# A change to a kernel

A Trainium2 kernel in raw Bass. Each change is traced through the code before it is run; then its result is given, and at the end why.

## The inputs

From the reference program:

~~~python
kernel_name = 'mk_lm_tower_d2_tok_ids2048_r4_48239a'
~~~

The reference program's inputs, by name, type and shape:

~~~text
x: int32 [8, 256]
L0_tok_Wq: float32 [4, 512, 128]
L0_tok_Wk: float32 [4, 512, 128]
L0_attn_Wr: float32 [2048, 512]
L0_attn_Wk: float32 [2048, 512]
L0_attn_Wv: float32 [2048, 512]
L0_attn_Wo: float32 [512, 2048]
L0_attn_time_decay: float32 [16, 128]
L0_attn_time_first: float32 [16, 128]
L0_attn_time_mix_k: float32 [1, 1, 512]
L0_attn_time_mix_v: float32 [1, 1, 512]
L0_attn_time_mix_r: float32 [1, 1, 512]
L0_ffn_w1: float32 [2048, 512]
L0_ffn_b1: float32 [2048]
L0_ffn_w2: float32 [512, 2048]
L0_ffn_b2: float32 [512]
L1_attn_Wq: float32 [512, 2048]
L1_attn_Wk: float32 [512, 2048]
L1_attn_Wv: float32 [512, 2048]
L1_attn_Wo: float32 [2048, 512]
L1_ffn_lut: float32 [16]
L1_ffn_gate_idx: int32 [1376, 512]
L1_ffn_up_idx: int32 [1376, 512]
L1_ffn_down_idx: int32 [512, 1376]
~~~

## The kernel

This version passes the check below. Parts that the changes do not touch are left out, as marked.

~~~python
from contextlib import ExitStack
import concourse.bass as bass
from concourse import mybir
ALU = mybir.AluOpType
ACT = mybir.ActivationFunctionType
AX = mybir.AxisListType
F32 = mybir.dt.float32
F16 = mybir.dt.float16
BF16 = mybir.dt.bfloat16
I32 = mybir.dt.int32
I16 = mybir.dt.int16
P = 128
B, S, D = 8, 256, 512
KT = D // P
NTOK = B * S
NT = NTOK // P
CH = 512
NC = NTOK // CH
TPC = CH // P
LAYERS = 4
# ... lines 21 to 23 left out
PW = 2048
# ... lines 25 to 35 left out
WORK = 7430
# ... lines 37 to 40 left out
GDEC_BLOCKS = GDEC_COLS // DEC
RW_PIECES = 2 * R_GROUPS
# ... lines 43 to 49 stand in the diff
C_MR, C_MK, C_MV, C_DECAY, C_FIRST, C_B1, C_LUT = 0, 4, 8, 12, 28, 44, 60
N_PAR = 76
K_ID, K_MASK, K_IOTA, K_ROW, K_PET, K_PE = 0, 128, 256, 260, 772, 1796
N_CONST = K_PE + 2 * D
PASSES = ((0, 0), (0, 1), (1, 0))
def build(nc, a):
    with ExitStack() as ctx:
        def sb(name, shape, dt):
            return ctx.enter_context(nc.sbuf_tensor(name, shape, dt))
        def sem(name):
            return ctx.enter_context(nc.semaphore(name))
        h = sb("h", [P, NT, D], F32)
        planes = sb("planes", [P, 6, KT * NTOK], F16)
        wa = sb("wa", [P, 16384], F16)
        stg = sb("stg", [P, 2, PW], F32)
        ident = sb("ident", [P, P], F32)
# ... lines 66 to 72 left out
        rstd = sb("rstd", [P, NT], F32)
# ... lines 74 to 78 left out
        rinv = sb("rinv", [P, 4], F32)
        work = sb("work", [P, WORK], F32)
# ... lines 81 to 86 stand in the diff
            return work[:, at:at + n // 2].bitcast(F16)
        def act_T(plane):
            return planes[:, plane, :].rearrange("p (k t) -> p k t", k=KT)
        tokT = [act_T(0), act_T(1)]
        def encR(half_, tt):
            at = (tt % TPC) * NTOK + (tt // TPC) * CH
            return planes[:, 2 + half_, at:at + D]
        h_flat = h.rearrange("p t d -> p (t d)")
        qs = [w16(i * 256, CH) for i in range(2)]
        ks = [w16(512 + i * 256, CH) for i in range(2)]
        prob = w32(1024, 768)
        pT = [w16(1792 + i * 384, 768) for i in range(2)]
        prob16 = [w16(1024 + i * 384, 768) for i in range(2)]
        prob_all = w16(1024, 1536)
        pT_all = w16(1792, 1536).rearrange("p (n q) -> p n q", n=12)
# ... lines 102 to 119 stand in the diff
            "pt_ps", "pt_hi", "pt_lo"))
        q_ps, k_ps, q_hi, k_hi, q_split, k_split = (sem(x) for x in (
            "q_ps", "k_ps", "q_hi", "k_hi", "q_split", "k_split"))
        scored, masked, row_max, exps, inv_sum, probs = (sem(x) for x in (
            "scored", "masked", "row_max", "exps", "inv_sum", "probs"))
        pT_ps, pT_hi, pT_split = (sem(x) for x in (
            "pT_ps", "pT_hi", "pT_split"))
        prob_hi, prob_lo, pT_in = (sem(x) for x in (
# ... lines 128 to 134 stand in the diff
            "mix_tmp", "mix_y", "mix_hi", "mix_lo"))
        r_ps, k2_ps, v_ps = (sem(x) for x in (
            "r_ps", "k2_ps", "v_ps"))
        r_sb, k_sb, kv_sb, scan_done, s_sb, o32_sb, o_hi, o_lo = (sem(x) for x in (
            "r_sb", "k_sb", "kv_sb", "scan_done", "s_sb", "o32_sb", "o_hi", "o_lo"))
        rw_hi, rw_lo, rw_out, rw_acc = (sem(x) for x in (
            "rw_hi", "rw_lo", "rw_out", "rw_acc"))
        rw_stored = [sem(f"rw_stored{i}") for i in range(2)]
        rw32_in = [sem(f"rw32_in{i}") for i in range(2)]
        rw_in = [sem(f"rw_in{i}") for i in range(4)]
        wo_ps, wo_acc = (sem(x) for x in (
            "wo_ps", "wo_acc"))
        idx_in, dec_out = (sem(x) for x in (
            "idx_in", "dec_out"))
        gidx_in, gdec_mask, gdec_leaf, gdec_done = (sem(x) for x in (
            "gidx_in", "gdec_mask", "gdec_leaf", "gdec_done"))
        gsplit, gfree = (sem(x) for x in (
            "gsplit", "gfree"))
        h_ps, g32, g_hi, g_lo, ff_out, ff_bank, ff_acc = (sem(x) for x in (
            "h_ps", "g32", "g_hi", "g_lo", "ff_out", "ff_bank", "ff_acc"))
        mv_ps, mv_hi, mv_lo, mo_ps, mo_hi, mo_lo, mw_ps, mw_acc = (sem(x) for x in (
            "mv_ps", "mv_hi", "mv_lo", "mo_ps", "mo_hi", "mo_lo", "mw_ps", "mw_acc"))
        ga_ps, up_ps, silu_sb, prod_sb, gl_hi, gl_lo = (sem(x) for x in (
            "ga_ps", "up_ps", "silu_sb", "prod_sb", "gl_hi", "gl_lo"))
        out_sem, tick = (sem(x) for x in (
            "out_sem", "tick"))
        te, ve, se, ge = nc.tensor, nc.vector, nc.scalar, nc.gpsimd
# ... lines 162 to 172 left out
        def pe_project(u, bank, done, w, x, between=None):
            for kt in range(KT):
                if kt == 1 and between is not None:
                    between()
                for n, (i, j) in enumerate(PASSES):
                    mm = te.matmul(ps[:, bank, :], w(i, kt), x(j, kt), start=(kt == 0 and n == 0),
                                   stop=(kt == KT - 1 and n == 2))
            mm.then_inc(done, 1)
# ... lines 181 to 215 left out
        def dve_max(dve, u):
            dve.wait_ge(scored, u + 1)
            mask = causal.rearrange("p (b k) -> p b k", b=1).to_broadcast([P, 2, P])
            for x in (ps[:, 2, 0:S].rearrange("p (b k) -> p b k", b=2), ps[:, 3, :].rearrange("p (b k) -> p b k", b=2)[:, :, P:S]):
                ins = ve.tensor_tensor(x, x, mask, ALU.add)
# ... lines 221 to 242 left out
        def dve_norm16(dve, u):
# ... lines 244 to 253 left out
            ve.tensor_tensor(out[:, :, P:384], ps[:, 3, :].rearrange("p (b k) -> p b k", b=2),
                             w[:, 1, :].rearrange("p (b k) -> p b k", k=1).to_broadcast([P, 2, S]), ALU.mult).then_inc(prob_hi, 1)
            dve.wait_ge(prob_hi, n + 1)
            for b in range(2):
# ... lines 258 to 260 left out
                ins = ve.scalar_tensor_tensor(prob16[1][:, at + P:at + 384], ps[:, 3, b * S:b * S + S], rinv[:, 2 + b:3 + b],
                                              prob16[0][:, at + P:at + 384], ALU.mult, ALU.subtract)
            ins.then_inc(prob_lo, 1)
# ... lines 264 to 269 left out
        def act_pT(act, u):
            act.wait_ge(pT_ps, nth(*TOK[u], (1, 2, 3)))
            se.activation(pT[0].rearrange("p (b k) -> p b k", b=2), pT_view(u), ACT.Copy).then_inc(pT_hi, 1)
        def dve_pT(dve, u):
            dve.wait_ge(pT_hi, nth(*TOK[u], (1, 2, 3)))
            ve.tensor_tensor(pT[1].rearrange("p (b k) -> p b k", b=2), pT_view(u),
                             pT[0].rearrange("p (b k) -> p b k", b=2), ALU.subtract).then_inc(pT_split, 1)
        TOK = [(0, 0), (0, 1), (1, 0), (0, 2), (1, 1), (2, 0), (0, 3), (1, 2), (3, 0), (2, 1), (1, 3), (2, 2), (3, 1), (2, 3), (3, 2), (3, 3)]
        def nth(l, c, layers):
            return sum(x in layers for x, _ in TOK[:TOK.index((l, c)) + 1])
        OUT_AT = [TOK.index((LAYERS - 1, c)) + 1 for c in range(NC)]
# ... lines 281 to 287 stand in the diff
        def chunk_rows(half_, c, which):
            return p_turn(half_, c, which).rearrange("p (b k) -> p b k", b=2)
        def sp_turn(sp, c, src, done):
            for half_ in range(2):
                sp.dma_start_transpose(p_turn(half_, c, 1 - src).rearrange("p (n q) -> p n q", n=6), p_turn(half_, c, src)).then_inc(done, 16)
        def sp_p1(sp, u):
            sp.wait_ge(probs, u + 1)
            sp_turn(sp, TOK[u][1], 0, p1T_in[TOK[u][1]])
        def sp_pr(sp, u):
            sp.wait_ge(pt_lo, nth(*TOK[u], (1, 2, 3)))
            sp_turn(sp, TOK[u][1], 1, pr_in[TOK[u][1]])
        def dve_norm_rows(dve, u):
# ... lines 300 to 308 left out
            ve.tensor_tensor(out[:, :, P:384], ps[:, 3, :].rearrange("p (b k) -> p b k", b=2),
                             w[:, 1, :].rearrange("p (b k) -> p b k", k=1).to_broadcast([P, 2, S]), ALU.mult).then_inc(p1_hi, 1)
            dve.wait_ge(p1_hi, nth(0, c, (0,)))
            for b in range(2):
                ve.scalar_tensor_tensor(low[:, b, 0:P], ps[:, 2, b * P:b * P + P], rinv[:, b:b + 1],
                                        out[:, b, 0:P], ALU.mult, ALU.subtract)
                ins = ve.scalar_tensor_tensor(low[:, b, P:384], ps[:, 3, b * S:b * S + S], rinv[:, 2 + b:3 + b],
                                              out[:, b, P:384], ALU.mult, ALU.subtract)
            ins.then_inc(probs, 1)
        def tok_dve_norm(dve, u):
            if TOK[u][0] == 0:
                dve_norm_rows(dve, u)
            else:
                dve_norm(dve, u)
        def p_rows(half_, c, b):
# ... lines 324 to 354 stand in the diff
                        te.matmul(ps[:, q, b * S:b * S + S], ew_tile(l, i, c * TPC + 2 * b)[:, q * P:q * P + P],
                                  p_cols(j, c, b)[:, 0:S], start=(n == 0), stop=False)
                    for n, (i, j) in enumerate(PASSES):
# ... lines 358 to 388 stand in the diff
            if l == 1:
                pe.wait_ge(probs, TOK.index((0, c)) + 1)
            else:
                pe.wait_ge(pr_in[c], 32 * (l - 1))
            for b in range(2):
                at, t0 = ps[:, 4 + b, :], b * 384
                for n, (x, y) in enumerate(PASSES):
                    te.matmul(at[:, 0:S], p_rows(x, c, b)[:, 0:P], pT[y][:, t0:t0 + S], start=(n == 0), stop=False)
                for n, (x, y) in enumerate(PASSES):
                    te.matmul(at[:, P:S], p_rows(x, c, b)[:, P:S], pT[y][:, t0 + S:t0 + 384], start=False, stop=(n == 2))
                for n, (x, y) in enumerate(PASSES):
                    mm = te.matmul(at[:, S:384], p_rows(x, c, b)[:, S:384], pT[y][:, t0 + S:t0 + 384], start=(n == 0), stop=(n == 2))
            mm.then_inc(pt_ps, 1)
        TOK_OUT = [1, 3, 0, 2]
        TO_BANK = [(6, 7, 3, 6), (6, 7, 3, 6), (6, 7, 0, 1), (6, 7, 4, 5)]
        def tok_out(pe, c, tiles=range(TPC)):
# ... lines 405 to 414 stand in the diff
                b, late = i // 2, i % 2
                if c < 2 and n == 2:
                    pe.wait_ge(probs, u + 1)
                if c < 2 and n == 3:
                    pe.wait_ge(to_free, TPC * c + 1)
                if c == 3 and n < 2:
                    pe.wait_ge(to_free, 2 * TPC + n + 1)
# ... lines 422 to 456 left out
        def sp_ln(sp, f, c, j):
            e = 16 * f + 4 * c + j
            tt = c * TPC + j
            sp.wait_ge(ln_lo16, 4 * TURNED.index((f, c)) + j + 1)
            dst = planes[:, 0:2, :].rearrange("p a (k t) -> p (a k) t", k=KT)[:, :, tt * P:tt * P + P]
# ... lines 462 to 465 left out
        def ln_dve_chunk(dve, f, c, chain):
            for j in range(TPC):
                ins = ve.bn_stats(stat[:, j, :], h[:, c * TPC + j, :])
            chain(ins)
            ln_dve_rstd(dve, f, c, chain)
        def ln_dve_rstd(dve, f, c, chain):
            for j in range(TPC):
                ins = ve.bn_aggr(mv[:, c * TPC + j, :], stat[:, j, :])
# ... lines 474 to 479 left out
        def ln_dve_x(dve, f, c, j):
            e = 16 * f + 4 * c + j
            tt = c * TPC + j
# ... lines 483 to 498 left out
        def ln_act(act, f, c, j):
            e = 16 * f + 4 * c + j
            tt = c * TPC + j
# ... lines 502 to 509 left out
            src = ln_bank(e).rearrange("p (k t) -> p k t", k=KT)
            se.activation(tokT[0][:, :, tt * P:tt * P + P], src, ACT.Copy).then_inc(ln_hi, 1)
        def ln_dve_lo(dve, f, c, j):
            e = 16 * f + 4 * c + j
            tt = c * TPC + j
# ... lines 515 to 519 left out
            src = ln_bank(e).rearrange("p (k t) -> p k t", k=KT)
# ... lines 521 to 530 left out
        def out_tile(pe, n, bank, pairs, banks=2):
# ... lines 532 to 568 left out
        def rw_part(q, piece, i, x):
            if RW_SLOT[q] < 2:
                at = (8192 if RW_SLOT[q] == 0 else 0) + piece * 2 * PW + i * PW + x * 1024
                return wa[:, at:at + 1024]
            return planes[:, 2 * RW_SLOT[q] - 2 + piece, (2 * i + x) * NTOK + CH:(2 * i + x) * NTOK + 3 * CH]
        def rw_w(q, what, i, kt, m):
            at = kt * RG * P + m * P
            return rw_part(q, what // 2, i, what % 2)[:, at:at + P]
        def rw_wo(q, i, m):
# ... lines 578 to 584 stand in the diff
        def at_most(value, most):
            if isinstance(value, int):
# ... lines 587 to 658 left out
        def rw_dve(dve, c, n):
# ... lines 660 to 668 left out
            for b in range(2):
                ins = ve.tensor_tensor_scan(s_buf[:, b, 1:257], w, kv_buf[:, b, 1:257], 0.0, ALU.mult, ALU.add)
# ... lines 671 to 718 left out
        def dec_block(dve, i):
            k = [0]
            def done(ins, apart=False):
# ... lines 722 to 799 left out
        def split(pool, k, before, dst, nth, n=PW):
# ... lines 801 to 948 left out
        MU = LAYERS * NC
# ... lines 950 to 954 left out
        def mo_q(pe, p, s, j, which, between=None):
# ... lines 956 to 964 left out
        def mo_v(pe, p, s, j, bank=VB):
# ... lines 966 to 1050 left out
        def mo_act_v(act, p, s, j, bank=VB):
# ... lines 1052 to 1073 left out
        def mo_dve_v(dve, p, s, j, bank=VB):
# ... lines 1075 to 1077 left out
        def mo_dve_acc(dve, p, s, tt, bank=FB):
# ... lines 1079 to 1198 left out
        def mix_act_copy(act, f, c, j):
# ... lines 1200 to 1206 left out
            src = ln_bank(e).rearrange("p (k t) -> p k t", k=KT)
# ... lines 1208 to 1228 left out
        def mix_lo_dve(dve, e):
            dve.wait_ge(mix_hi, e + 1)
            ve.tensor_tensor(mix_dst(e, 1), mix_out(e), mix_dst(e, 0), ALU.subtract).then_inc(mix_lo, 1)
# ... lines 1232 to 1240 left out
        def mix_hi_act(act, e):
            act.wait_ge(mix_y, e + 1)
            se.activation(mix_dst(e, 0), mix_out(e), ACT.Copy).then_inc(mix_hi, 1)
# ... lines 1244 to 1246 left out
        def rw_split_act(act, j, parts=range(2)):
            act.wait_ge(rw_stored[j % 2], 16 * (j // 2 + 1))
            for x in parts:
                act.wait_ge(rw32_in[x], 16 * (j + 1))
                at = j % 2 * 2 * PW + x * RW_HALF
                se.activation(wa[:, at:at + RW_HALF], stg[:, 0, x * RW_HALF:x * RW_HALF + RW_HALF], ACT.Copy).then_inc(rw_hi, 1)
        def rw_split_pool(pool, j):
            at = j % 2 * 2 * PW
            for z in range(2):
                pool.wait_ge(rw_hi, 2 * j + z + 1)
# ... lines 1257 to 1304 stand in the diff
                    pe_transpose_probs(pe, u)
                else:
# ... lines 1307 to 1328 stand in the diff
            pe.wait_ge(abs_done, 2 * F_GROUPS)
            te.matmul(ps[:, 3, 0:8], ones, wsum[:, :], start=True, stop=True).then_inc(wsum_ps, 1)
            tok_out(pe, 2, (2, 3))
            tok_pt(pe, u)
            tok_out(pe, 3)
        def tok_act_out(act, c, tiles=range(TPC)):
# ... lines 1335 to 1355 stand in the diff
        def tok_act_pt(act, u):
# ... lines 1357 to 1363 stand in the diff
            for r in rows:
# ... lines 1365 to 1387 stand in the diff
                act_q(act, u + 1)
                act_k(act, u + 1)
                if u == MU - 3:
# ... lines 1391 to 1396 left out
                elif u in OUT_AT:
                    tok_act_out(act, OUT_AT.index(u))
# ... lines 1399 to 1411 stand in the diff
                if u in ABS_LATE:
# ... lines 1413 to 1418 stand in the diff
                if u == MU - 3:
                    mix_hi_act(act, 5)
            u = MU - 2
            tok_act_pT(act, u)
# ... lines 1423 to 1437 left out
            rw_split_act(act, u, (0,))
            rw_split_act(act, u, (1,))
# ... lines 1440 to 1471 stand in the diff
            if TOK[u][0] > 0:
                dve_pT(dve, u)
        def tok_dve_pt(dve, u):
# ... lines 1475 to 1520 stand in the diff
                if u == OUT_AT[0] + 1:
                    dve.wait_ge(row_lo, NT)
                    ve.memset(x_buf(0)[:, :, :, 0:1], 0.0).then_inc(setup_done, 1)
                    ln_chunk(dve, ln_dve_x, 0, 0)
                if u == MU - 4:
# ... lines 1526 to 1568 left out
        def steps8(eng, pairs, own, nxt):
            with eng.Fori(0, pairs) as p:
                for s in range(8):
                    if s < 7:
                        nxt(eng, p, s + 1)
                    else:
# ... lines 1575 to 1605 stand in the diff
            def load_ff(i):
# ... lines 1607 to 1624 stand in the diff
                    sp.wait_ge(rw_stored[1], 16 + 16 * (q + 1))
                elif q == 2:
                    for k in range(2):
                        sp.wait_ge(rw_stored[k], 16 + 16 * (RW_PIECES // 2))
                elif q == 3:
                    sp.wait_ge(to_ps, NT)
# ... lines 1631 to 1634 left out
                if RW_SLOT[q] < 2:
                    at = 8192 if RW_SLOT[q] == 0 else 0
                    dst = wa[:, at:at + 8192].rearrange("p (a n) -> p a n", a=2)
                    src = rw16[:, 2 * g:2 * g + 2, :]
                else:
                    x = 2 * RW_SLOT[q] - 2
                    dst = planes[:, x:x + 2, :].rearrange("p a (k t) -> p (a k) t", k=KT)[:, :, CH:3 * CH]
                    src = rw16[:, 2 * g:2 * g + 2, :].rearrange("p a (k t) -> p (a k) t", k=KT)
                sp.dma_start(dst, src).then_inc(rw_in[RW_SLOT[q]], 16)
            for j in range(RW_PIECES - 1):
                if j == RW_PIECES - 2:
                    load_rw(0)
                if j in ABS_AT[:-1] and j not in ABS_LATE:
                    sp.wait_ge(abs_done, ABS_AT.index(j) + 1)
# ... lines 1649 to 1725 left out
            def load_gl(i):
                n = (G_WIDTH if i % 3 < 2 else D_WIDTH)[i // 3]
                at = sum((G_WIDTH if x % 3 < 2 else D_WIDTH)[x // 3] for x in range(i))
                sp.wait_ge(w_ready, WR_GL + i - 1)
                sp.dma_start(stg[:, i % 2, 0:n], dec_dram[:, at:at + n]).then_inc(stg_full[i % 2], 16)
# ... lines 1731 to 1751 left out
            for tt in range(NT - TPC, NT):
                sp.wait_ge(wo_acc, 2 + O_GL + 4 * 2 * NC + tt + 1)
                sp.dma_start(a["out"][:, tt:tt + 1, :], h[:, tt:tt + 1, :]).then_inc(out_sem, 16)
# ... lines 1755 to 1770 stand in the diff
                dst = weight_slot("ffn", g)[:, k * PW:k * PW + PW]
                ternary(pool, k, P_FF[k] + g, k, dst, 2 * g + k)
# ... lines 1773 to 1813 left out
            gl_w(1)
            for b in range(GDEC_BLOCKS):
# ... lines 1816 to 1823 stand in the diff
            se.activation(wdec[:, :], wtmp[:, :], ACT.Exp, scale=-1.0).then_inc(act_chain, 1)
            rw_act_all(act)
            ff_act_all(act)
            act.wait_ge(g_lo, NF)
            act_q(act, MU)
            act_k(act, MU)
# ... lines 1830 to 1845 left out
        def _(dve):
            k = [0]
            def chain(ins):
                k[0] += 1
                ins.then_inc(dve_chain, 1)
# ... lines 1851 to 1856 left out
            ve.memset(rsum[:, :], 0.0).then_inc(dec_out, 16)
            ve.memset(stat[:, :, :], 0.0).then_inc(dec_chain, 1)
# ... lines 1859 to 1870 stand in the diff
            dve.wait_ge(abs_done, 2 * F_GROUPS)
            ve.memset(x_buf(1)[:, :, :, 0:1], 0.0).then_inc(setup_done, 1)
            for b in range(2):
                for x in (kv_buf, s_buf):
                    ins = ve.memset(x[:, b, 0:1], 0.0)
# ... lines 1876 to 1964 left out
def kernel(**inputs):
# ... lines 1966 to 1969 left out
    W = {k: np.asarray(v) for k, v in inputs.items()}
# ... lines 1971 to 1978 left out
    tok_w = np.stack([flat(rows(W["L0_tok_Wq"][i], P), rows(W["L0_tok_Wk"][i], P)) for i in range(LAYERS)])
# ... lines 1980 to 1994 left out
    parts, at = [], 0
# ... lines 1996 to 2011 left out
    consts = np.concatenate([
        np.eye(P, dtype=f), np.where(i[None, :] > i[:, None], f(-1e30), f(0)),
        (i[:, None] + P * np.arange(KT)[None, :]).astype(f),
        np.broadcast_to(np.arange(D, dtype=f), (P, D)), flat(rows(enc.T, S)), flat(rows(enc, D))], axis=1)
# ... lines 2016 to 2028 left out
~~~

## The check

Each version is built for the chip and then run in the instruction-level simulator with its race detector on. The run must end, and the outputs must be finite and agree with the reference within bounds. A version can fail by a data race, a semaphore race, a deadlock, NaN or inf, wrong values, a read of memory that it has not written, or a refusal by the build. The simulator fills memory that was never written with NaN and refuses most reads of bytes that still belong to an earlier tile.

## Change 1, to the kernel above

~~~diff
--- before.py
+++ after.py
@@ -43,7 +43,7 @@
 RW_HALF = PW // 2
 RW_UNITS = NC * R_GROUPS
 RW_SLOT = [(0, 3, 1, 2)[q % 4] for q in range(RW_UNITS - R_GROUPS)] + [(0, 3, 2)[q % 3] for q in range(R_GROUPS)]
-P_RW = LAYERS // 2
+P_RW = 0
 P_FF = [P_RW, P_RW + 2 * F_GROUPS]
 P_MO = [n + F_GROUPS for n in P_FF]
 P_GL = [n + 2 * M_GROUPS for n in P_MO]
@@ -81,6 +81,8 @@
         ps = ctx.enter_context(nc.psum_tensor("ps", [P, 8, 512], F32))
         dec_dram = a["glu_dec"]
         rw16 = nc.dram_tensor("rw16", (P, RW_PIECES, 2 * PW), F16, kind="Internal").ap()
+        tab_first = nc.dram_tensor("tab_first", (D, 2 * P), F32, kind="Internal").ap()
+        tab_rest = nc.dram_tensor("tab_rest", (D, (LAYERS - 1) * 2 * P), F32, kind="Internal").ap()
         def w32(at, n):
             return work[:, at:at + n]
         def w16(at, n):
@@ -102,18 +104,24 @@
         b2row = planes[:, 4, :].bitcast(F32).rearrange("p (k t) -> p k t", k=KT)[:, 0:2, (NC - 1) * CH // 2:NC * CH // 2]
         tok_tmp = [w32(2560 + i * 512, 512) for i in range(4)]
         stg_full = [sem(f"stg_full{i}") for i in range(2)]
-        consts_in, rest_in, b2_in = (sem(x) for x in (
-            "consts_in", "rest_in", "b2_in"))
-        w_ready, tw_hi, pet_in = (sem(x) for x in (
-            "w_ready", "tw_hi", "pet_in"))
+        rest_in, b2_in = (sem(x) for x in (
+            "rest_in", "b2_in"))
+        w_ready, pet_in, ident_in, ids_in = (sem(x) for x in (
+            "w_ready", "pet_in", "ident_in", "ids_in"))
+        tw_in = [sem(f"tw_in{i}") for i in range(LAYERS)]
+        tab_in = [sem(f"tab_in{i}") for i in range(2)]
+        pew_ps, pew_sb, first_pre, first_sum, rest_pre = (sem(x) for x in (
+            "pew_ps", "pew_sb", "first_pre", "first_sum", "rest_pre"))
+        first_in = [sem(f"first_in{c}") for c in range(NC)]
+        more_in = [sem(f"more_in{c}") for c in range(NC)]
         setup_done, abs_done, wsum_ps, scale_done, b2_added = (sem(x) for x in (
             "setup_done", "abs_done", "wsum_ps", "scale_done", "b2_added"))
         dve_chain, act_chain, pool_chain, dec_chain = (sem(x) for x in (
             "dve_chain", "act_chain", "pool_chain", "dec_chain"))
-        enc32, enc_hi, enc_lo, row32, row_hi, row_lo = (sem(x) for x in (
-            "enc32", "enc_hi", "enc_lo", "row32", "row_hi", "row_lo"))
-        ew_ps, ew_hi, ew_lo, p1_hi = (sem(x) for x in (
-            "ew_ps", "ew_hi", "ew_lo", "p1_hi"))
+        row32, row_hi, row_lo = (sem(x) for x in (
+            "row32", "row_hi", "row_lo"))
+        ew_hi, ew_lo, p1_hi = (sem(x) for x in (
+            "ew_hi", "ew_lo", "p1_hi"))
         p1T_in = [sem(f"p1T_in{c}") for c in range(NC)]
         pr_in = [sem(f"pr_in{c}") for c in range(NC)]
         pt_ps, pt_hi, pt_lo = (sem(x) for x in (
@@ -128,7 +136,6 @@
             "prob_hi", "prob_lo", "pT_in"))
         to_ps, to_free = (sem(x) for x in (
             "to_ps", "to_free"))
-        cols_in = sem("cols_in")
         ln_stat, ln_rstd, ln_x_ready, ln_T, ln_hi, ln_done = (sem(x) for x in (
             "ln_stat", "ln_rstd", "ln_x_ready", "ln_T", "ln_hi", "ln_done"))
         mix_tmp, mix_y, mix_hi, mix_lo = (sem(x) for x in (
@@ -281,7 +288,20 @@
         def outs_before(u):
             return TPC * sum(x < u for x in OUT_AT)
         LN_UNIT = OUT_AT[0] + 2
-        TOK_W = wa[:, 8192:16384].rearrange("p (i l q k d) -> p i l q k d", i=2, l=LAYERS, q=2, k=KT)
+        tok_w32 = wa[:, 8192:16384].bitcast(F32)
+        TOK_W = tok_w32.rearrange("p (l q k d) -> p l q k d", l=LAYERS, q=2, k=KT)
+        def first_rows(c):
+            return planes[:, 0, c * NTOK:c * NTOK + NTOK].bitcast(F32)
+        def first_tile(c, j):
+            return first_rows(c)[:, j * S:j * S + S]
+        more_rows = planes[:, 1, 0:6144].bitcast(F32)
+        def more_tile(j):
+            return more_rows[:, j * 768:j * 768 + 768]
+        def pew_part(l):
+            if l < LAYERS - 1:
+                return planes[:, 1, 6144 + (l - 1) * 1024:6144 + l * 1024].bitcast(F32)
+            return w32(5152, 512)
+        PEW_BANK = (4, 6, 7, 5)
         def p_turn(half_, c, which):
             at = c * NTOK + CH + which * 768
             return planes[:, 4 + half_, at:at + 768]
@@ -324,31 +344,40 @@
             return p_turn(half_, c, 0)[:, b * 384:b * 384 + 384]
         def p_cols(half_, c, b):
             return p_turn(half_, c, 1)[:, b * 384:b * 384 + 384]
+        def ew_rows(l, c):
+            if l == LAYERS - 1:
+                return wa[:, 8192 + c * 2048:8192 + c * 2048 + 2048]
+            return h16[:, c * 4096 + (l - 1) * 2048:c * 4096 + l * 2048]
         def ew_tile(l, half_, tt):
-            at = l % 2 * 8192 + tt * 512 + half_ * 256
-            return h16[:, at:at + 256]
-        def ew_pair(l, half_, c, b):
-            at = l % 2 * 8192 + (c * TPC + 2 * b) * 512
-            return h16[:, at:at + 1024].rearrange("p (t i d) -> p t i d", t=2, i=2)[:, :, half_, :]
+            at = tt % TPC * 512 + half_ * 256
+            return ew_rows(l, tt // TPC)[:, at:at + 256]
+        def ew_chunk(l, half_, c):
+            return ew_rows(l, c).rearrange("p (t i d) -> p t i d", t=TPC, i=2)[:, :, half_, :]
+        def ew_nth(l, c):
+            return (LAYERS - 1) * c + l
         h16 = h_flat.bitcast(F16)
-        def tok_project0(pe, u, c, q, bank, done):
-            if q == 0:
-                pe.wait_ge(enc_lo, KT * (c + 1))
-                pe.wait_ge(w_ready, 1)
-            pe_project(u, bank, done, lambda i, kt: TOK_W[:, i, 0, q, kt, :], lambda j, kt: tokT[j][:, kt, c * CH:c * CH + CH])
+        def tok_project0(pe, c):
+            if c == 0:
+                pe.wait_ge(first_sum, 1)
+                pe.wait_ge(ident_in, 16)
+            else:
+                pe.wait_ge(first_in[c], 64)
+            for q, done in ((0, q_ps), (1, k_ps)):
+                for j in range(TPC):
+                    mm = te.transpose(ps[:, q, j * P:j * P + P], first_tile(c, j)[:, q * P:q * P + P], ident[:, :])
+                mm.then_inc(done, 1)
         def tok_project(pe, u):
             l, c = TOK[u]
             if u > OUT_AT[0]:
                 pe.wait_ge(to_free, outs_before(u - 1))
             if l == 0:
-                tok_project0(pe, u, c, 0, 0, q_ps)
-                tok_project0(pe, u, c, 1, 1, k_ps)
+                tok_project0(pe, c)
                 return
             if l == 1:
                 pe.wait_ge(p1T_in[c], 32)
             else:
                 pe.wait_ge(pt_lo, nth(l - 1, c, (1, 2, 3)))
-            pe.wait_ge(ew_lo, 2 * nth(l - 1, c, (0, 1, 2)))
+            pe.wait_ge(ew_lo, ew_nth(l, c))
             for q, done in ((0, q_ps), (1, k_ps)):
                 for b in range(2):
                     for n, (i, j) in enumerate(PASSES):
@@ -358,31 +387,15 @@
                         mm = te.matmul(ps[:, q, b * S + P:b * S + S], ew_tile(l, i, c * TPC + 2 * b + 1)[:, q * P:q * P + P],
                                        p_cols(j, c, b)[:, S:384], start=False, stop=(n == 2))
                 mm.then_inc(done, 1)
-        def ew_bank(u, b):
-            return 7 if b == 1 else 6 if u == 0 or TOK[u - 1][0] == 0 else 2
-        def tok_ew(pe, u, b):
-            l, c = TOK[u]
-            k = nth(l, c, (0, 1, 2)) - 1
-            if b == 0:
-                pe.wait_ge(enc_lo, KT * (c + 1))
-                pe.wait_ge(w_ready, l + 2)
-                if ew_bank(u, 0) == 2:
-                    pe.wait_ge(probs, u + 1)
-            else:
-                if u > LN_UNIT:
-                    pe.wait_ge(ln_done, TPC)
-                if u in OUT_AT:
-                    pe.wait_ge(to_free, TPC * OUT_AT.index(u) + 2)
-            if k > 0:
-                pe.wait_ge(ew_lo, 2 * k - 1 + b)
-            for z in range(2):
-                tt = c * TPC + 2 * b + z
+        def tok_pew(pe, l):
+            if l == 0:
+                pe.wait_ge(pet_in, 16)
+            pe.wait_ge(tw_in[l], 16)
+            for x in range(2):
                 for kt in range(KT):
-                    for n, (i, j) in enumerate(PASSES):
-                        mm = te.matmul(ps[:, ew_bank(u, b), z * S:z * S + S].rearrange("p (q d) -> p q d", q=2),
-                                       tokT[j][:, kt, tt * P:tt * P + P], TOK_W[:, i, l + 1, :, kt, :],
-                                       start=(kt == 0 and n == 0), stop=(kt == KT - 1 and n == 2))
-            mm.then_inc(ew_ps, 1)
+                    mm = te.matmul(ps[:, PEW_BANK[l], x * S:x * S + S].rearrange("p (q d) -> p q d", q=2), peT[:, kt, x * P:x * P + P],
+                                   TOK_W[:, l, :, kt, :], start=(kt == 0), stop=(kt == KT - 1))
+            mm.then_inc(pew_ps, 1)
         def tok_pt(pe, u):
             l, c = TOK[u]
             pe.wait_ge(pT_split, nth(l, c, (1, 2, 3)))
@@ -405,10 +418,8 @@
             u = OUT_AT[c]
             if c == 0:
                 pe.wait_ge(row_lo, NT)
-            if c > 1:
+            if c > 0:
                 pe.wait_ge(ln_done, TPC)
-            pe.wait_ge(ew_lo, 2 * nth(*TOK[u - 1], (0, 1, 2)))
-            pe.wait_ge(ew_lo, 2 * nth(*TOK[u - 1], (0, 1, 2)))
             pe.wait_ge(pt_lo, nth(LAYERS - 1, c, (1, 2, 3)))
             for n in tiles:
                 i = TOK_OUT[n]
@@ -578,7 +589,7 @@
             return rw_part(q, 1, i, 1)[:, m * D:m * D + D]
         def rw_uses(q):
             return RW_SLOT[:q + 1].count(RW_SLOT[q])
-        WR_FF = LAYERS
+        WR_FF = 0
         WR_MO = WR_FF + 2 * F_GROUPS
         WR_GL = WR_MO + 4 * M_GROUPS
         MO_PAIRS = M_GROUPS // 2
@@ -1257,48 +1268,40 @@
                 for x in range(z * RW_HALF, z * RW_HALF + RW_HALF, CH):
                     ins = ge.tensor_tensor(wa[:, at + PW + x:at + PW + x + CH], stg[:, 0, x:x + CH], wa[:, at + x:at + x + CH], ALU.subtract)
                 ins.then_inc(rw_lo, 1)
-        COLS_AT = {0: (8, 9), 1: (10, 11), 2: (12, 13), 3: (14, 15)}
+        EW_AT = {2: [(1, 1)], 3: [(2, 1), (3, 1)], 5: [(1, 2)], 6: [(2, 2), (3, 2)], 8: [(1, 3)], 9: [(2, 3), (3, 3)]}
+        MORE_AT = {1: 1, 4: 2, 7: 3}
         ABS_AT = (1, 2, 3, 4, 6, 10, 11, 13)
         ABS_LATE = (1, 6)
         ROWS_AT = {3: (0, 1), 4: (2, 3, 4), 5: (5, 6, 7), 6: (8, 9, 10, 11), 7: (12, 13, 14, 15)}
         assert LN_UNIT == MU - 5
-        def tok_scores(pe, u, ew0):
+        def tok_scores(pe, u):
             pe.wait_ge(q_split, u + 1)
             pe.wait_ge(k_split, u + 1)
             for b in range(2):
                 t0 = b * S
                 for n, (i, j) in enumerate(PASSES):
                     te.matmul(ps[:, 3, b * S:b * S + S], qs[i][:, t0 + P:t0 + S], ks[j][:, t0:t0 + S], start=(n == 0), stop=(n == 2))
-            if ew0:
-                pe.wait_ge(ew_lo, ew0)
             for b in range(2):
                 t0 = b * S
                 for n, (i, j) in enumerate(PASSES):
                     mm = te.matmul(ps[:, 2, b * P:b * P + P], qs[i][:, t0:t0 + P], ks[j][:, t0:t0 + P], start=(n == 0), stop=(n == 2))
             mm.then_inc(scored, 1)
         def tok_pe(pe):
-            pe.wait_ge(w_ready, 1)
-            for kt in range(KT):
-                pe.wait_ge(enc_lo, kt + 1)
-                for q, done in ((0, q_ps), (1, k_ps)):
-                    for n, (i, j) in enumerate(PASSES):
-                        mm = te.matmul(ps[:, q, :], TOK_W[:, i, 0, q, kt, :], tokT[j][:, kt, 0:CH], start=(kt == 0 and n == 0),
-                                       stop=(kt == KT - 1 and n == 2))
-                    if kt == KT - 1:
-                        mm.then_inc(done, 1)
-            tok_scores(pe, 0, 0)
-            tok_ew(pe, 0, 0)
+            tok_pew(pe, 0)
+            for l in range(1, LAYERS):
+                tok_pew(pe, l)
+            tok_project0(pe, 0)
+            tok_scores(pe, 0)
             tok_project(pe, 1)
             pe.wait_ge(probs, 1)
-            tok_ew(pe, 0, 1)
-            tok_scores(pe, 1, 0)
+            tok_scores(pe, 1)
+            pe.wait_ge(first_pre, NC - 1)
+            pe.wait_ge(pew_sb, LAYERS - 1)
             for u in range(1, MU - 2):
                 l, c = TOK[u]
                 tok_project(pe, u + 1)
                 if u in OUT_AT:
                     tok_out(pe, OUT_AT.index(u))
-                if l < LAYERS - 1:
-                    tok_ew(pe, u, 0)
                 if l > 0:
                     if nth(*TOK[u - 1], (1, 2, 3)) > 0:
                         pe.wait_ge(pt_lo, nth(*TOK[u - 1], (1, 2, 3)))
@@ -1307,22 +1310,18 @@
                     pe.wait_ge(probs, u + 1)
                 if u in OUT_AT:
                     pe.wait_ge(to_free, outs_before(u + 1))
-                tok_scores(pe, u + 1, 2 * nth(l, c, (0, 1, 2)) - 1 if l < LAYERS - 1 and ew_bank(u, 0) == 2 else 0)
-                if l < LAYERS - 1:
-                    tok_ew(pe, u, 1)
+                tok_scores(pe, u + 1)
                 if u == LN_UNIT:
-                    pe.wait_ge(ew_lo, 2 * nth(l, c, (0, 1, 2)))
                     ln_chunk(pe, ln_pe, 0, 0)
                 if l > 0:
                     tok_pt(pe, u)
             u = MU - 2
-            pe.wait_ge(ew_lo, 2 * nth(*TOK[u - 1], (0, 1, 2)))
             pe.wait_ge(to_free, 2 * TPC)
             pe_transpose_probs(pe, u)
             pe.wait_ge(pt_lo, nth(*TOK[u - 1], (1, 2, 3)))
             tok_project(pe, u + 1)
             tok_pt(pe, u)
-            tok_scores(pe, u + 1, 0)
+            tok_scores(pe, u + 1)
             tok_out(pe, 2, (0, 1))
             u = MU - 1
             pe_transpose_probs(pe, u)
@@ -1335,21 +1334,31 @@
             for n in tiles:
                 act.wait_ge(to_ps, TPC * c + n + 1)
                 se.activation(h[:, c * TPC + TOK_OUT[n], :], ps[:, TO_BANK[c][n], :], ACT.Copy).then_inc(to_free, 1)
-        def tok_act_ew(act, u, b):
-            l, c = TOK[u]
-            act.wait_ge(ew_ps, 2 * nth(l, c, (0, 1, 2)) - 1 + b)
-            se.activation(ew_pair(l + 1, 0, c, b), ps[:, ew_bank(u, b), :].rearrange("p (t d) -> p t d", t=2), ACT.Copy).then_inc(ew_hi, 1)
-        def cols_act(act, ns):
-            for n in ns:
-                c = n // KT
-                act.wait_ge(enc32, n + 1)
-                se.activation(tokT[0][:, n % KT, c * CH:c * CH + CH], tok_tmp[n % 4], ACT.Copy).then_inc(enc_hi, 1)
-        def tok_w_dst(i, x):
-            at = 8192 + x * 4096 + i * 1024
-            return wa[:, at:at + 1024]
-        def tok_w_act(act, i):
-            act.wait_ge(stg_full[i % 2], 16 * (i // 2 + 1))
-            se.activation(tok_w_dst(i, 0), stg[:, i % 2, 0:1024], ACT.Copy).then_inc(tw_hi, 1)
+        def pew_act(act, l):
+            act.wait_ge(pew_ps, l + 1)
+            se.activation(pew_part(l), ps[:, PEW_BANK[l], :], ACT.Copy).then_inc(pew_sb, 1)
+        def first_act(act, c):
+            act.wait_ge(pew_ps, 1)
+            src = ps[:, PEW_BANK[0], :].rearrange("p (b n) -> p b n", b=1).to_broadcast([P, 2, 2 * S])
+            se.activation(first_rows(c).rearrange("p (b n) -> p b n", b=2), src, ACT.Copy).then_inc(first_pre, 1)
+        def more_act(act, c):
+            if c == 0:
+                act.wait_ge(pew_sb, LAYERS - 1)
+            else:
+                act.wait_ge(ew_lo, ew_nth(LAYERS - 1, c - 1))
+            for l in range(1, LAYERS):
+                for b in range(2):
+                    dst = more_rows.rearrange("p (t l d) -> p t l d", t=TPC, l=LAYERS - 1)[:, 2 * b:2 * b + 2, l - 1, :]
+                    ins = se.activation(dst, pew_part(l).rearrange("p (t d) -> p t d", t=2), ACT.Copy)
+            ins.then_inc(rest_pre, 1)
+        def more_chunk(l):
+            return more_rows.rearrange("p (t l d) -> p t l d", t=TPC, l=LAYERS - 1)[:, :, l - 1, :]
+        def ew_act(act, which):
+            for l, c in which:
+                act.wait_ge(more_in[c], 64)
+                if l == LAYERS - 1:
+                    act.wait_ge(pew_ps, LAYERS)
+                se.activation(ew_chunk(l, 0, c), more_chunk(l), ACT.Copy).then_inc(ew_hi, 1)
         def tok_act_pT(act, u):
             if TOK[u][0] > 0:
                 act_pT(act, u)
@@ -1357,7 +1366,7 @@
             act.wait_ge(pt_ps, nth(*TOK[u], (1, 2, 3)))
             se.activation(chunk_rows(0, TOK[u][1], 1), pt_view, ACT.Copy).then_inc(pt_hi, 1)
         def tok_act_abs(act, k):
-            act.wait_ge(stg_full[1], 16 * (LAYERS // 2 + k + 1))
+            act.wait_ge(stg_full[1], 16 * (k + 1))
             col = k % 2 * 4 + k // 2
             se.activation(stg[:, 1, :], stg[:, 1, :], ACT.Abs, accum_out=wsum[:, col:col + 1]).then_inc(abs_done, 1)
         def rows_act(act, rows):
@@ -1365,23 +1374,20 @@
                 act.wait_ge(row32, r + 1)
                 se.activation(encR(0, r), tok_tmp[r % 4], ACT.Copy).then_inc(row_hi, 1)
         def tok_act(act):
-            tok_w_act(act, 0)
-            cols_act(act, (0, 1))
-            tok_w_act(act, 1)
-            cols_act(act, (2, 3, 4, 5))
+            first_act(act, 1)
+            for l in range(1, LAYERS):
+                pew_act(act, l)
             act_q(act, 0)
             act_k(act, 0)
-            cols_act(act, (6, 7))
+            more_act(act, 0)
             act_exp(act, 0)
-            tok_act_ew(act, 0, 0)
-            tok_w_act(act, 2)
-            tok_act_pT(act, 0)
+            first_act(act, 2)
             act_q(act, 1)
             act_k(act, 1)
-            tok_act_ew(act, 0, 1)
-            cols_act(act, COLS_AT[0])
-            tok_w_act(act, 3)
+            first_act(act, 3)
+            ew_act(act, [(1, 0)])
             act_exp(act, 1)
+            ew_act(act, [(2, 0), (3, 0)])
             rw_split_act(act, 0)
             for u in range(1, MU - 2):
                 l, c = TOK[u]
@@ -1399,13 +1405,9 @@
                 rows_act(act, ROWS_AT.get(u - 1, ()))
                 if u in ABS_AT and u not in ABS_LATE:
                     tok_act_abs(act, ABS_AT.index(u))
-                if l < LAYERS - 1:
-                    tok_act_ew(act, u, 0)
-                cols_act(act, COLS_AT.get(u, ()))
                 tok_act_pT(act, u)
                 rw_split_act(act, u)
-                if l < LAYERS - 1:
-                    tok_act_ew(act, u, 1)
+                ew_act(act, EW_AT.get(u, ()))
                 if u == LN_UNIT:
                     ln_chunk(act, mix_act_copy, 0, 0)
                 act_exp(act, u + 1)
@@ -1413,6 +1415,8 @@
                     tok_act_abs(act, ABS_AT.index(u))
                 if l > 0:
                     tok_act_pt(act, u)
+                if u in MORE_AT:
+                    more_act(act, MORE_AT[u])
                 if u == MU - 4:
                     mix_hi_act(act, 0)
                     mix_hi_act(act, 1)
@@ -1440,32 +1444,18 @@
             mix_hi_act(act, 10)
             mix_hi_act(act, 11)
             tok_act_out(act, 3)
-        def tok_dve_ew(dve, u, b):
-            l, c = TOK[u]
-            dve.wait_ge(ew_hi, 2 * nth(l, c, (0, 1, 2)) - 1 + b)
-            ve.tensor_tensor(ew_pair(l + 1, 1, c, b), ps[:, ew_bank(u, b), :].rearrange("p (t d) -> p t d", t=2),
-                             ew_pair(l + 1, 0, c, b), ALU.subtract).then_inc(ew_lo, 1)
-        def cols_dve(dve, ns):
-            for n in ns:
-                if n >= 4:
-                    dve.wait_ge(enc_lo, n - 3)
-                    dve.wait_ge(cols_in, 16)
-                if n == 1:
-                    dve.wait_ge(pet_in, 16)
-                c, kt = n // KT, n % KT
-                ve.scalar_tensor_tensor(tok_tmp[n % 4].rearrange("p (b t) -> p b t", b=2),
-                                        tok_cols[:, c * CH:c * CH + CH].rearrange("p (b t) -> p b t", b=2), iota[:, kt:kt + 1],
-                                        peT[:, kt:kt + 1, :].to_broadcast([P, 2, S]), ALU.is_equal, ALU.add).then_inc(enc32, 1)
-        def cols_lo(dve, ns):
-            for n in ns:
-                c = n // KT
-                dve.wait_ge(enc_hi, n + 1)
-                ve.tensor_tensor(tokT[1][:, n % KT, c * CH:c * CH + CH], tok_tmp[n % 4], tokT[0][:, n % KT, c * CH:c * CH + CH],
-                                 ALU.subtract).then_inc(enc_lo, 1)
+        def ew_dve(dve, which):
+            for l, c in which:
+                dve.wait_ge(ew_hi, ew_nth(l, c))
+                ve.tensor_tensor(ew_chunk(l, 1, c), more_chunk(l), ew_chunk(l, 0, c), ALU.subtract).then_inc(ew_lo, 1)
+        def first_dve(dve):
+            dve.wait_ge(first_in[0], 64)
+            dve.wait_ge(pew_ps, 1)
+            x = first_rows(0).rearrange("p (b n) -> p b n", b=2)
+            pew = ps[:, PEW_BANK[0], :].rearrange("p (b n) -> p b n", b=1).to_broadcast([P, 2, 2 * S])
+            ve.tensor_tensor(x, pew, x, ALU.add).then_inc(first_sum, 1)
         def rows_dve(dve, r):
-            if r < 4:
-                dve.wait_ge(enc_lo, NT - 3 + r)
-            else:
+            if r >= 4:
                 dve.wait_ge(row_lo, r - 3)
             ve.scalar_tensor_tensor(tok_tmp[r % 4], row, tok_rows[:, r:r + 1], pe_rows[:, r % 2, :], ALU.is_equal, ALU.add).then_inc(row32, 1)
         def tok_dve_pT(dve, u):
@@ -1475,46 +1465,30 @@
             dve.wait_ge(pt_hi, nth(*TOK[u], (1, 2, 3)))
             ve.tensor_tensor(chunk_rows(1, TOK[u][1], 1), pt_view, chunk_rows(0, TOK[u][1], 1), ALU.subtract).then_inc(pt_lo, 1)
         def tok_dve(dve, chain, setup):
-            cols_dve(dve, (0, 1))
-            for n in range(2, 6):
-                cols_lo(dve, (n - 2,))
-                cols_dve(dve, (n,))
-            cols_lo(dve, (4, 5))
+            setup()
+            first_dve(dve)
             dve_q(dve, 0)
             dve_k(dve, 0)
-            cols_dve(dve, (6, 7))
-            setup()
             dve_max(dve, 0)
-            cols_lo(dve, (6, 7))
             tok_dve_norm(dve, 0)
-            tok_dve_ew(dve, 0, 0)
-            tok_dve_pT(dve, 0)
             dve_q(dve, 1)
             dve_k(dve, 1)
-            cols_dve(dve, COLS_AT[0][:1])
-            tok_dve_ew(dve, 0, 1)
-            cols_dve(dve, COLS_AT[0][1:])
+            ew_dve(dve, [(1, 0)])
             dve_max(dve, 1)
-            cols_lo(dve, COLS_AT[0])
+            ew_dve(dve, [(2, 0), (3, 0)])
             tok_dve_norm(dve, 1)
             for u in range(1, MU - 2):
                 l, c = TOK[u]
                 dve_q(dve, u + 1)
                 dve_k(dve, u + 1)
-                cols_dve(dve, COLS_AT.get(u, ()))
-                if l < LAYERS - 1:
-                    tok_dve_ew(dve, u, 0)
                 tok_dve_pT(dve, u)
                 dve_max(dve, u + 1)
-                if u > 0:
-                    cols_lo(dve, COLS_AT.get(u, ()))
                 for r in ROWS_AT.get(u, ()):
                     rows_dve(dve, r)
                 if u == OUT_AT[0] + 1:
                     dve.wait_ge(to_free, TPC)
                     ln_dve_chunk(dve, 0, 0, chain)
-                if l < LAYERS - 1:
-                    tok_dve_ew(dve, u, 1)
+                ew_dve(dve, EW_AT.get(u, ()))
                 tok_dve_norm(dve, u + 1)
                 if l > 0:
                     tok_dve_pt(dve, u)
@@ -1575,31 +1549,31 @@
                         with eng.If(p < pairs - 1):
                             nxt(eng, p + 1, 0)
                     own(eng, p, s)
-        peT = h_flat[:, 3072:4096].rearrange("p (k t) -> p k t", k=KT)
-        tok_cols = h_flat[:, 1024:3072].bitcast(I32)
+        peT = h_flat[:, 7168:8192].rearrange("p (k t) -> p k t", k=KT)
         row = w32(4608, D)
         tok_rows_i = work[:, 5120:5136].bitcast(I32)
         tok_rows = work[:, 5136:5152]
         pe_rows = w32(6144, 2 * D).rearrange("p (a d) -> p a d", a=2)
         ones = w32(7200, P)
         mask32 = work[:, 6000:6132]
-        iota = work[:, 6128:6132]
         block = ctx.enter_context(nc.Block())
         @block.sync
         def _(sp):
-            sp.dma_start(tok_cols[:, 0:CH], a["tok_cols"][:, 0:CH]).then_inc(consts_in, 16)
-            sp.dma_start(mask32, a["consts"][:, P:P + 132]).then_inc(consts_in, 16)
-            sp.dma_start(peT[:, 0, :], a["consts"][:, K_PET:K_PET + S]).then_inc(consts_in, 16)
-            sp.dma_start(peT[:, 1:KT, :].rearrange("p k t -> p (k t)"), a["consts"][:, K_PET + S:K_PET + KT * S]).then_inc(pet_in, 16)
-            sp.dma_start(tok_cols[:, CH:NTOK], a["tok_cols"][:, CH:NTOK]).then_inc(cols_in, 16)
+            def store_rows(l, q):
+                tab = tab_first if l == 0 else tab_rest
+                at = (max(l - 1, 0) * 2 + q) * P
+                src = a["tok_w"][l][:, q * CH:q * CH + CH].rearrange("p (k d) -> p k d", k=KT)
+                sp.dma_start(tab[:, at:at + P].rearrange("(k p) d -> p k d", p=P), src).then_inc(tab_in[min(l, 1)], 16)
+            store_rows(0, 0), store_rows(0, 1)
+            sp.dma_start(tok_rows_i, a["tok_rows"]).then_inc(ids_in, 16)
+            sp.dma_start(peT.rearrange("p k t -> p (k t)"), a["consts"][:, K_PET:K_PET + KT * S]).then_inc(pet_in, 16)
+            sp.dma_start(ident[:, :], a["consts"][:, 0:P]).then_inc(ident_in, 16)
+            for l in range(1, LAYERS):
+                store_rows(l, 0), store_rows(l, 1)
+            sp.dma_start(mask32, a["consts"][:, P:P + 132]).then_inc(rest_in, 16)
             sp.dma_start(row, a["consts"][:, K_ROW:K_ROW + D]).then_inc(rest_in, 16)
             sp.dma_start(pe_rows.rearrange("p a d -> p (a d)"), a["consts"][:, K_PE:K_PE + 2 * D]).then_inc(rest_in, 16)
-            sp.dma_start(tok_rows_i, a["tok_rows"]).then_inc(rest_in, 16)
-            sp.dma_start(ident[:, :], a["consts"][:, 0:P]).then_inc(rest_in, 16)
             sp.dma_start(par[:, :], a["par"]).then_inc(rest_in, 16)
-            for i in range(2, LAYERS):
-                sp.wait_ge(w_ready, i - 1)
-                sp.dma_start(stg[:, i % 2, 0:1024], a["tok_w"][i]).then_inc(stg_full[i % 2], 16)
             def load_rw32(j, x):
                 at = x * RW_HALF
                 sp.dma_start(stg[:, 0, at:at + RW_HALF], a["rw_w"][j][:, at:at + RW_HALF]).then_inc(rw32_in[x], 16)
@@ -1607,18 +1581,16 @@
                 sp.dma_start(stg[:, i % 2, :], a["ff_w"][i]).then_inc(stg_full[i % 2], 16)
             def load_abs(i):
                 sp.dma_start(stg[:, 1, :], a["ff_w"][i]).then_inc(stg_full[1], 16)
-            sp.wait_ge(w_ready, LAYERS - 1)
             load_rw32(0, 0), load_rw32(0, 1)
+            load_abs(0)
             sp_p1(sp, 0)
-            sp.wait_ge(w_ready, LAYERS)
-            load_abs(0)
             def store_rw(j):
                 sp.wait_ge(rw_lo, 2 * j + 2)
                 sp.dma_start(rw16[:, j, :], wa[:, j % 2 * 2 * PW:(j % 2 + 1) * 2 * PW]).then_inc(rw_stored[j % 2], 16)
             def load_rw(q):
                 if q < 2:
                     if q == 0:
-                        sp.wait_ge(ew_ps, 2 * (MU - NC))
+                        sp.wait_ge(k_ps, MU)
                     else:
                         sp.wait_ge(to_ps, NT)
                     sp.wait_ge(rw_stored[0], 16 + 16 * (q + 1))
@@ -1755,16 +1727,37 @@
             sp.wait_ge(out_sem, 16 * (NC - 1 + TPC))
         @block.gpsimd
         def _(pool):
-            for i in range(LAYERS):
-                pool.wait_ge(tw_hi, i + 1)
-                for x in range(0, 1024, CH):
-                    ins = ge.tensor_tensor(tok_w_dst(i, 1)[:, x:x + CH], stg[:, i % 2, x:x + CH], tok_w_dst(i, 0)[:, x:x + CH], ALU.subtract)
-                ins.then_inc(w_ready, 1)
+            def gather_first(c):
+                for j in range(TPC):
+                    at = bass.IndirectOffsetOnAxis(ap=tok_rows_i[:, c * TPC + j:c * TPC + j + 1], axis=0)
+                    if c == 0:
+                        ge.indirect_dma_start(out=first_tile(c, j), out_offset=None, in_=tab_first, in_offset=at).then_inc(first_in[c], 16)
+                    else:
+                        ge.indirect_dma_start(out=first_tile(c, j), out_offset=None, in_=tab_first, in_offset=at,
+                                              compute_op=ALU.add).then_inc(first_in[c], 16)
+            def gather_more(c):
+                pool.wait_ge(rest_pre, c + 1)
+                for j in range(TPC):
+                    at = bass.IndirectOffsetOnAxis(ap=tok_rows_i[:, c * TPC + j:c * TPC + j + 1], axis=0)
+                    ge.indirect_dma_start(out=more_tile(j), out_offset=None, in_=tab_rest, in_offset=at,
+                                          compute_op=ALU.add).then_inc(more_in[c], 16)
+            pool.wait_ge(ids_in, 16)
+            pool.wait_ge(tab_in[0], 32)
+            gather_first(0)
+            pool.wait_ge(first_pre, 1)
+            gather_first(1)
+            pool.wait_ge(tab_in[1], 32 * (LAYERS - 1))
+            gather_more(0)
+            for c in range(2, NC):
+                pool.wait_ge(first_pre, c)
+                gather_first(c)
             for u in range(MU):
                 for r in ROWS_AT.get(u - 1, ()):
                     pool.wait_ge(row_hi, r + 1)
                     ge.tensor_tensor(encR(1, r), tok_tmp[r % 4], encR(0, r), ALU.subtract).then_inc(row_lo, 1)
                 rw_split_pool(pool, u)
+                if u in MORE_AT:
+                    gather_more(MORE_AT[u])
                 if u == OUT_AT[0] + 1:
                     ln_pool_chunk(pool, 0, 0)
             def ffn_piece(g, k):
@@ -1816,8 +1809,8 @@
                 gdec_pool_split(pool, b)
         @block.scalar
         def _(act):
-            se.dma_start(stg[:, 0, 0:1024], a["tok_w"][0]).then_inc(stg_full[0], 16)
-            se.dma_start(stg[:, 1, 0:1024], a["tok_w"][1]).then_inc(stg_full[1], 16)
+            for l in range(LAYERS):
+                se.dma_start(tok_w32[:, l * 1024:l * 1024 + 1024], a["tok_w"][l]).then_inc(tw_in[l], 16)
             tok_act(act)
             se.activation(wtmp[:, :], par[:, C_DECAY:C_DECAY + HEADS], ACT.Exp).then_inc(act_chain, 1)
             act.wait_ge(act_chain, 1)
@@ -1859,12 +1852,12 @@
             ve.memset(mv[:, :, :], 0.0).then_inc(mw_ps, 8)
             ve.memset(rstd[:, :], 0.0).then_inc(mw_acc, 8)
             def setup():
-                dve.wait_ge(rest_in, 80)
+                dve.wait_ge(rest_in, 64)
+                dve.wait_ge(ids_in, 16)
                 lut = par[:, C_LUT:C_LUT + 16].bitcast(I32).rearrange("p (j b) -> p j b", b=2)
                 ve.tensor_tensor(lutx[:, :], lut[:, :, 0], lut[:, :, 1], ALU.bitwise_xor)
                 ve.tensor_copy(causal[:, :], mask32[:, 0:P])
                 chain(ve.tensor_copy(tok_rows, tok_rows_i))
-            dve.wait_ge(consts_in, 48)
             tok_dve(dve, chain, setup)
             dve.wait_ge(to_free, NT)
             dve.wait_ge(rw_lo, 2 * RW_PIECES)
~~~

### Trace

1. Diff, in order.
   - `P_RW` goes to 0 (`stg_full` base).
   - DRAM tables `tab_first` (512,256) and `tab_rest` (512,768) are added.
   - Semaphores `tw_in`, `tab_in`, `pew_ps`, `pew_sb`, `first_pre`, `first_sum`, `rest_pre`, `first_in`, `more_in`, `ident_in` and `ids_in` are added. `enc_*`, `ew_ps`, `tw_hi`, `consts_in` and `cols_in` go.
   - `TOK_W` becomes fp32 in `wa[8192:16384]`. `first_rows` is in plane 0, `more_rows` in plane 1, `pew_part` in plane 1 and `work[5152:5664]`. `PEW_BANK` is (4,6,7,5).
   - `ew_rows` is in h16 for l=1,2 and in wa for l=3.
   - `tok_project0` becomes transposes, `tok_pew` replaces `tok_ew`, and `tok_out` waits change. `WR_FF` is 0.
   - The ACT, DVE and Pool unit schedules change through `EW_AT` and `MORE_AT`.
   - SP stores tables and loads `stg` at once; `load_rw(0)` waits on `k_ps`. Pool gathers. ACT loads `tok_w`. `setup` runs first on DVE.

2. Tables. `store_rows` maps weight row k*128+p to table row k*128+p. Layer 0 uses columns 0:128 and 128:256. For l=3, q=1, `at` = (2*2+1)*128 = 640, ending at 768. `tab_in[0]` gets 2*16 = 32 and `tab_in[1]` gets 6*16 = 96; Pool waits for exactly these. `ids_in` 16 precedes the index reads. The one-hot over 512 entries times W equals the gathered row, so the algebra holds once PE@W is added.

3. Positional part. Bank l receives x=0 in columns 0:256 and x=1 in 256:512, four fp32 matmuls each. The second `start` clears the bank's bits after the first group is finished, and the columns are disjoint. A chunk has tiles even, odd, even, odd; `to_broadcast([P, 2, 2 * S])` repeats the 512 columns twice, which matches 1024 floats of `first_rows(c)`.

4. Sizes. Plane 0: 4*2048 = 8192 halves. Plane 1: 6144 + 2*1024 = 8192. `pew_part(3)` ends at 5664, below `mask32` at 6000 and above `tok_rows` ending at 5152. `tok_w32` is 4096 floats, 1024 per layer. No SBUF tensor grows.

5. Is anything in the overlays overwritten early? `ew_rows(3,0)` covers layer 0's fp32 weights; `ew_act` waits `pew_ps >= 4` for l=3. `peT` at floats 7168:8192 is h16 14336:16384, exactly `ew_rows(2,3)`; it is written at u=9, after ACT's `pew_act(3)` waited `pew_ps` 4. The ew of l=1,2 for chunk c lies in h chunk c, overwritten only after `to_ps`, which PE raises after those projections. Closed.

6. First units. Pool gathers c=0 without add. DVE waits `first_in[0]` 64 and `pew_ps` 1, then raises `first_sum`. PE waits `first_sum` and `ident_in`, transposes four [128,128] fp32 slices into bank 0 and four into bank 1, giving [d, token] as before. For c=1, `first_act(1)` raises `first_pre` to 1, and the add-gather follows it; PE waits 64. For c=2,3 Pool waits 2 and 3, so each accumulate meets a finished prefill.

7. Can the start block itself? Pool's `gather_more(0)` needs `rest_pre` 1, from ACT after `act_q(0)`, `act_k(0)`; those need only gather 0. PE's `first_pre >= 3` comes after `scores(1)`; ACT reaches `first_act(3)` after q and k of unit 1, already projected. ACT `ew_act (1,0)` precedes `act_exp(1)`, and DVE `ew_dve (1,0)` precedes `dve_max(1)`: same order on both sides. No cycle.

8. Counts of ew. `ew_nth(l,c)` = 3c+l; production runs (1,0),(2,0),(3,0),(1,1) and on to (3,3) = 12. Project of (1,1), TOK index 4, is issued at u=3 and needs 4; `EW_AT[2]` makes it. Index 7 (1,2) is issued at u=6 and needs 7, made at u=5. Index 10 (1,3) needs 10, made at u=8. Index 13 (2,3) needs 11, made at u=9. `more_act(1)` at u=1 waits `ew_lo` 3, `more_act(2)` at u=4 waits 6, `more_act(3)` at u=7 waits 9; all exist by then. Each protects `more_rows` from DVE's earlier reads, and `rest_pre` c+1 precedes the add-gather.

9. Does the later `load_rw(0)` wait block SP? It sits at the second-last rw piece and wants `k_ps >= 16`. PE issues the sixteenth after pt of unit 13 and `to_free` 8. Pt of unit 13, (2,3), needs the turn of (1,3), index 10, much earlier. The k=7 abs load follows j=11. Later pieces are consumed after this point. Slot 0 lies over `ew_rows(3,*)`, whose last reader is that same project. Closed on the printed lines; part of the SP loop is left out.

10. Removed waits. `rows_dve` for r<4 lost `enc_lo`; at u=3 DVE has long since waited on `scored` and `p1_hi` values later than `setup`, so `tok_rows` is complete, and `tok_tmp` has no earlier user. `tok_out(1)` gains `ln_done` 4, replacing the wait inside `tok_ew`. Banks 4 to 7 are first reused after `first_pre` 3 and `pew_sb` 3. `rest_in` has four DMAs, 64. `stg_full[1]` starts at 0, matching k+1; `WR_FF` 0 matches the removed four `w_ready` increments.

11. x_buf(0)'s memset at u=10 waits `row_lo` 16. ACT's `rows_act` for rows 12 to 15 comes after `more_act(3)`, so `pew_part(3)` is finished wherever that buffer lies. The gather's index reads are covered too: DVE took `ew_hi` 10 at u=8, after ACT saw `more_in[3]` 64.

12. Bank 4 has two readers. `first_act(1)` waits only `pew_ps` 1. `first_dve` waits `first_in[0]` and the same `pew_ps` 1. Are they ordered? No line orders them. The copies for c=2,3 are ordered, behind `act_q(0)`, which follows `first_sum`. The Trainium skill's PSUM page says any two engines on one bank and quadrant at once collide, reads against reads included. Both accesses only read, so no bytes change and no value in a simulation depends on order. Whether the check's detector counts two readers as a bank conflict is not settled by the printed lines. This one stays open.

13. Legality. `first_dve` has one PSUM input. The transposes are fp32 into PSUM. Pool touches no PSUM. The accumulating DMAs are issued from GpSimd, where the Trainium skill's DMA page puts accumulation, and within one gather their destinations are disjoint tiles.

14. Weighing. Schedules, counts, overlays and algebra agree. The one real exposure is the unordered ACT and DVE read of bank 4; if counted, it would show first, as B. The riskiest new write, the add-gather into `more_rows`, is closed by `pool.wait_ge(rest_pre, c + 1)` with `act.wait_ge(ew_lo, ew_nth(LAYERS - 1, c - 1))`. The forecast leans to a pass, with that reservation.

Verdict before the run: it passes the check (chance of passing: 62 in 100).

### Result

The version failed with a data race.

~~~text
PsumBankConflict: PSUM bank conflict (core 0): DVE READ(ps) and the earlier Activation READ(ps) both use PSUM bank 4, partitions 0-31, and nothing orders them: the earlier instruction is Activation instruction #5 and engine DVE is only synchronized with Activation instructions through #0.
Prior Instruction I-1511 : ACT Activation wait:S[pew_ps]>=1 out=[dt.float32@planes_set+1024:[[24576, 128], [1, 1024]]] in=[dt.float32@ps_set+2048:[[4096, 128], [0, 2], [1, 512]], 0, 1, 0] func=ActivationFunctionType.Copy  update:S[first_pre]++1
Current Instruction I-4196 : DVE TensorTensor wait:S[pew_ps]>=1 out=[dt.float32@planes_set:[[24576, 128], [1, 1024]]] in=[dt.float32@ps_set+2048:[[4096, 128], [0, 2], [1, 512]], dt.float32@planes_set:[[24576, 128], [1, 1024]]] op=AluOpType.add  update:S[first_sum]++1
~~~

## Trying a fix

Step 12 found it: I-1511 is the copy of `first_act(act, 1)`, I-4196 the add of `first_dve`, and both wait only for `pew_ps` 1 before reading bank 4. The detector does count two readers. DVE needs that copy's own increment, `first_pre` 1.

~~~diff
--- before.py
+++ after.py
@@ -1452,4 +1452,5 @@
             dve.wait_ge(first_in[0], 64)
             dve.wait_ge(pew_ps, 1)
+            dve.wait_ge(first_pre, 1)
             x = first_rows(0).rearrange("p (b n) -> p b n", b=2)
             pew = ps[:, PEW_BANK[0], :].rearrange("p (b n) -> p b n", b=1).to_broadcast([P, 2, 2 * S])
~~~

`first_pre` 1 is raised by the ACT copy itself, so DVE's read of bank 4 follows it. That copy needs only `pew_ps` 1, so no cycle arises. The increments for c=2 and c=3 come after it on ACT, and their reads follow `first_sum` through `q_ps`. No space total or other count moves. The remaining risk is a second fault, hidden so far, in the many rewritten schedules, partly behind left-out lines. Chance of passing: 77 in 100.

The patched version passed the check.

The run confirms that ordering DVE's add behind ACT's first copy removes the conflict, and that no second fault shows under this check; the patched version was not run on a chip. The patch cures the fault and gives up only an overlap of two reads of bank 4, which the rule forbids. The `pew_ps` wait kept in `first_dve` is now implied. The try says that both wait only for `pew_ps` 1, but `first_dve` also waits for `first_in[0]` 64; that counts the gather for c=0, which Pool issues before its own wait for `first_pre` 1, so it does not order DVE behind ACT's copy. "their reads follow `first_sum` through `q_ps`" rests on the left-out body of `act_q`, so it is likely. The printed lines show no other place to mend.

## Why change 1 failed

The rule that decides the case comes from the check's message and the Trainium skill's PSUM page alike: two engines may not use one bank and quadrant at once, two reads included.

Before the change, `tok_dve_ew` waited for `ew_hi`, raised by ACT's copy of the same bank, and the positional term came to DVE from `peT` in SBUF.

A chip could be harmed: where the reads overlap, the page gives `PSUM_COLLISION`, status 1004, and mostly wrong data for colliding readers. Whether the gather's delay would keep them apart in time was not run.

The trace in hindsight. Step 12 found the exact pair and cited the right page, then called it open: "Both accesses only read, so no bytes change and no value in a simulation depends on order." That weighed the values and not the rule, under which unordered reads of one bank and quadrant by two engines are a fault in themselves. The missing order was visible in the printed waits before the run.

Step 14 then weighed a demonstrated missing order as a reservation and leaned to a pass. The printed `tok_act` does place the copies for c=2 and c=3 behind `act_q(0)`, but step 12's claim that `act_q(0)` follows `first_sum` rests on a body that is left out, so from the printed lines it was likely rather than shown. The patched version leaves that order as it was and passes, which agrees with the claim. Recounting the `ew_nth` values (4, 7, 10, 11), `rest_in` at 64 and `tab_in` at 32 and 96 finds them right.

To carry over. When a change lets ACT and DVE both read one bank and quadrant of PSUM, find a wait, or a chain of waits through other engines, that puts one read after the other; a shared wait on the producer's semaphore does not order them, and two reads still conflict.
